# A change to a kernel

A Trainium2 kernel in raw Bass. Each change is traced through the code before it is run; then its result is given, and at the end why.

## The inputs

From the reference program:

~~~python
kernel_name = 'mk_macaron_d1_jaxref_r8_966d9e'
~~~

The reference program's inputs, by name, type and shape:

~~~text
L0_attn_hidden_states: float32 [16, 256, 128]
L0_attn_Wq: float32 [128, 128]
L0_attn_Wk: float32 [128, 128]
L0_attn_Wv: float32 [128, 128]
L0_attn_Wb: float32 [128, 4]
L0_attn_conv_q_w: float32 [128, 4]
L0_attn_conv_k_w: float32 [128, 4]
L0_attn_conv_v_w: float32 [128, 4]
L0_attn_ms_w3: float32 [128, 3]
L0_attn_ms_w15: float32 [128, 15]
L0_attn_ms_w31: float32 [128, 31]
L0_attn_kernel_mix_w: float32 [96, 32]
L0_attn_channel_mixer_w: float32 [128, 128]
L0_attn_fusion_w1: float32 [140, 256]
L0_attn_fusion_b1: float32 [256]
L0_attn_fusion_w2: float32 [256, 12]
L0_attn_fusion_b2: float32 [12]
L0_attn_o_norm_w: float32 [32]
L0_attn_Wo: float32 [128, 128]
L0_ffn_gate_w: float32 [8, 128]
L0_ffn_wi_gate: float32 [8, 512, 128]
L0_ffn_wi_up: float32 [8, 512, 128]
L0_ffn_wo: float32 [8, 128, 512]
~~~

## The kernel

This version passes the check below. Parts that the changes do not touch are left out, as marked.

~~~python
from contextlib import ExitStack
import numpy as np
import concourse.bass as bass
from concourse import mybir
F32 = mybir.dt.float32
F32R = mybir.dt.float32r
BF16 = mybir.dt.bfloat16
U32 = mybir.dt.uint32
ALU = mybir.AluOpType
ACT = mybir.ActivationFunctionType
AX = mybir.AxisListType
P = 128
BATCH, SEQ, D = 16, 256, 128
H, DH = 4, 32
CHUNK = 32
# ... lines 16 to 19 left out
NCH = SEQ // CHUNK
# ... lines 21 to 36 left out
SEQS = GRP * P // SEQ
HALVES = 2
HCH = NCH // HALVES
NH = NCH * H
# ... lines 41 to 43 left out
NGRP = NT // GRP
# ... lines 45 to 87 left out
def bc(ap, shape):
    return ap.to_broadcast(list(shape))
# ... lines 90 to 92 left out
    def sb(self, name, shape, dt=F32):
        return self.ctx.enter_context(self.nc.sbuf_tensor(name, list(shape), dt))
    def ps(self, name, shape, dt=F32):
        return self.ctx.enter_context(self.nc.psum_tensor(name, list(shape), dt))
    def sem(self, name):
        return self.ctx.enter_context(self.nc.semaphore(name))
class Raw:
# ... lines 100 to 110 left out
        self.part = m.sb("part", [P, NEAR + 3, D])
# ... lines 112 to 132 left out
    def folding(self, pool, k, folded):
# ... lines 134 to 198 left out
        pool.tensor_tensor(near[:, 0:3, :], near[:, 0:3, :], self.part[:, NEAR:, DH:D], ALU.add).then_inc(folded, 1)
# ... lines 200 to 214 left out
class Steps:
    def __init__(self, eng, sem, base=0):
        self.eng, self.sem, self.base, self.n = eng, sem, base, 0
    def done(self, ins):
        self.n += 1
        ins.then_inc(self.sem, 1)
        self.eng.wait_ge(self.sem, self.base + self.n)
# ... lines 222 to 238 left out
def mark_spots(dve, link, k, g, base, lane, by_lane, by_base, spots, marked):
# ... lines 240 to 244 left out
    dve.tensor_tensor(spots[:, :, 1, :], by_base,
                      bc(k.spots[:, S_TILE + g * GRP:S_TILE + (g + 1) * GRP].unsqueeze(2), [P, GRP, NL]),
# ... lines 247 to 256 left out
def route(nc, io, keep, raw):
    k = keep
    with ExitStack() as ctx:
        m = Memory(nc, ctx)
        sem = lambda s: m.sem("r1_" + s)
        sb = lambda s, shape, dt=F32: m.sb("r1_" + s, shape, dt)
# ... lines 263 to 323 left out
        def _(dve):
            steps = Steps(dve, chain)
            link = steps.done
# ... lines 327 to 337 left out
            def factor(g):
                dve.wait_ge(rooted, g + 1)
                link(dve.reciprocal(rstd[:, own(g)], std[:, own(g)]))
# ... lines 341 to 351 left out
            def one_hot(g):
                dve.wait_ge(ranked, g + 1)
                link(dve.tensor_tensor(
                    hot[:], bc(k.const[:, C_IOTA:C_IOTA + E].unsqueeze(1).unsqueeze(1), [P, GRP, TOPK, E]),
                    bc(index[:, :, 0:TOPK].unsqueeze(3), [P, GRP, TOPK, E]), ALU.is_equal))
# ... lines 357 to 372 left out
            def mark(g):
# ... lines 374 to 376 left out
                behind(dve, listed, g)
                mark_spots(dve, link, k, g, base[:], lane[:], by_lane[:], by_base[:], spots[:], marked)
            dve.memset(warm[:], 0.0).then_inc(warmed, 1)
            for i, eps in enumerate((LN_EPS, L2_EPS, RMS_EPS)):
# ... lines 381 to 422 left out
            dve.tensor_tensor(k.inv[:], found[:], plist[:, NL:2 * NL], ALU.add).then_inc(indexed, 1)
# ... lines 424 to 427 left out
            link(dve.reciprocal(share[:, :, 0], gap[:]))
# ... lines 429 to 431 left out
        def _(act):
# ... lines 433 to 441 left out
            def keep(g):
                for n in range(2):
                    act.wait_ge(turned, g * 2 + n + 1)
                    act.activation(xT[:, n * 512:n * 512 + 512], ptr[:, n, :], ACT.Copy).then_inc(evac, 1)
# ... lines 446 to 462 left out
        def _(pe):
            def turn(g):
                pe.wait_ge(xgot[g], 16)
                for n in range(2):
                    behind(pe, evac, 2 * g + n - 1 if g else 0)
# ... lines 468 to 471 left out
            def score(g):
# ... lines 473 to 475 left out
                behind(pe, ranked, g - 1)
# ... lines 477 to 479 left out
            def count(g):
                pe.wait_ge(counted, g + 1)
                flat = hot[:].rearrange("p a b c -> p a (b c)")
                pe.matmul(ppos[:, 0:GRP * TOPK * E], k.upper[:], flat, start=True, stop=False)
                for j in range(GRP - 1):
                    pe.matmul(ppos[:, (j + 1) * TOPK * E:GRP * TOPK * E], k.ones[:],
                              bc(flat[:, j:j + 1, :], [P, GRP - 1 - j, TOPK * E]), start=False, stop=False)
                pe.matmul(ppos[:, 0:GRP * TOPK * E], k.ones[:], bc(seen[g % 2][:], [P, GRP, TOPK * E]),
# ... lines 488 to 524 left out
            pe.wait_ge(mgot, 16 * H)
# ... lines 526 to 545 left out
def keep_clock(pe, k, bank, count):
    ident = k.const[:, C_ID:C_ID + P].bitcast(BF16)
    for _ in range(count):
        pe.matmul(bank[:, 0:2 * P], ident[:, 0:P], ident, start=True, stop=True)
def clear_part(sp, table, n, blank, done):
    flat = table.rearrange("(p r) d -> p (r d)", p=P)
    step = blank.shape[1]
    end = min((n + 1) * step, flat.shape[1])
    sp.dma_start(flat[:, n * step:end], blank[:, 0:end - n * step]).then_inc(done, 16)
def clear(sp, table, parts, blank, done):
    flat = table.rearrange("(p r) d -> p (r d)", p=P)
    size = flat.shape[1] // parts
    for n in range(parts):
        sp.dma_start(flat[:, n * size:(n + 1) * size], blank[:, 0:size]).then_inc(done, 16)
def load_expert(sp, io, w, e, got):
    sp.dma_start(w[:].rearrange("p a b -> p (a b)"), io.wexp[bass.ds(e * P, P), :]).then_inc(got, 16)
def experts(nc, io, keep, name, raw=None, spent=None):
    k = keep
    with ExitStack() as ctx:
        m = Memory(nc, ctx)
        sem = lambda s: m.sem(f"{name}_{s}")
        sb = lambda s, shape, dt=F32: m.sb(f"{name}_{s}", shape, dt)
# ... lines 568 to 578 left out
        pt, po = m.ps(f"{name}_pt", [P, 2, 512]), m.ps(f"{name}_po", [P, 2, 512])
# ... lines 580 to 626 left out
        def down_bank(tile):
            return po[:, tile % 2, 0:P]
# ... lines 629 to 696 left out
        def _(pe):
            def turn(q, part):
# ... lines 699 to 702 left out
                behind(pe, xsplit, 2 * q - 1 + part if q else 0)
# ... lines 704 to 712 left out
            def down(tile):
                q, s = divmod(tile, CT)
                par = q % 2
                if s == 0:
                    pe.wait_ge(hidden, NB * q + (NB if q < LAST else FT))
                    behind(pe, dgot[par], 16 * (q // 2))
                if q == LAST and s == 2:
                    pe.wait_ge(hidden, NB * q + NB)
                behind(pe, rready, tile - 1)
# ... lines 722 to 725 left out
            def gate_up(q, n):
                par = q % 2
                c, f = divmod(n, FT)
                behind(pe, hidden, NB * q + n - 1)
                cols = slice(c * HALF, c * HALF + HALF)
                fs = slice(f * P, f * P + P)
                for i, bank in enumerate((pg, pu)):
                    out = bank[n % 2][:, 0:HALF]
# ... lines 734 to 758 left out
        def _(act):
            def high_rows(q, part):
                act.wait_ge(turned, 2 * q + part + 1)
                cols = slice(FIRST_PART, CAP) if part else slice(0, FIRST_PART)
                act.activation(xhi[q % 2][:, cols], pt[:, part, 0:cols.stop - cols.start], ACT.Copy).then_inc(evac, 1)
            def high(q, i):
# ... lines 765 to 767 left out
                act.activation(whi[par][:, i, :], w[par][:, i, :], ACT.Copy).then_inc(rounded, 1)
# ... lines 769 to 843 left out
        def _(pool):
# ... lines 845 to 863 left out
            if raw:
# ... lines 865 to 877 left out
                assert sent == NT
# ... lines 879 to 899 left out
def behind(eng, sem, value):
    if value > 0:
        eng.wait_ge(sem, value)
def substitute(eng, link, nmat, inv, prod, first, last):
    for j in range(first, last):
        shape = [P, CHUNK - 1 - j, j + 1]
        part = prod[:, 0:shape[1] * shape[2]].rearrange("p (i c) -> p i c", i=shape[1])
        factor = nmat[:, j, j + 1:CHUNK].unsqueeze(2)
        link(eng.tensor_tensor(part, bc(inv[:, j:j + 1, 0:j + 1], shape), bc(factor, shape), ALU.mult))
        rest = inv[:, j + 1:CHUNK, 0:j + 1]
        link(eng.tensor_tensor(rest, rest, part, ALU.add))
def attention(nc, io, keep, spent):
    k = keep
    UNITS, TURNS, TERMS = 6, 8, 3
    QUARTERS, QN = 4, NCH // 4
# ... lines 915 to 917 left out
    Z_APART, Z_STACKED, Z_NEAR = 0, 1, 2
    strip = lambda i: slice(i * CHUNK, i * CHUNK + CHUNK)
    with ExitStack() as ctx:
        m = Memory(nc, ctx)
        sem = lambda s: m.sem("a_" + s)
        sb = lambda s, shape, dt=F32: m.sb("a_" + s, shape, dt)
        second = k.w[:].rearrange("p a b -> p (a b)")[:, 0:GRP * D].rearrange("p (j d) -> p j d", d=D)
        stat, mv = sb("stat", [P, GRP, 6]), sb("mv", [P, GRP, 2])
        std, rstd = sb("std", [P, GRP]), sb("rstd", [P, GRP])
        xhi, xlo = ([sb(f"x{n}{i}", [P, SEQS, XW], F32R) for i in range(2)] for n in ("hi", "lo"))
        kq = sb("kq", [P, 3, NCH, SEQS, CHUNK])
# ... lines 929 to 944 stand in the diff
        at_first = lambda begin, shape: k.first_rows[:, begin:begin + int(np.prod(shape))]
        z = [at_first(0, (NCH, SEQS, CHUNK)).rearrange("p (n s c) -> p n s c", n=NCH, s=SEQS)] \
            + [sb(f"z{i}", [P, NCH, SEQS, CHUNK])[:] for i in (1, 2)]
# ... lines 948 to 955 left out
        lg = [sb(f"lg{i}", [P, HCH * H, 3]) for i in range(2)]
        top, oss, ors = sb("ltop", [P, HCH * H]), sb("oss", [P, HCH * H]), sb("ors", [P, HCH * H])
# ... lines 958 to 971 left out
        pp = m.ps("a_pp", [P, 3, 512])
        po = m.ps("a_po", [P, 2, 512])
        pc = m.ps("a_pc", [P, 512])
        pread, pstate = pc[:, 0:P], pc[:, P:2 * P]
        oback = (pp[:, 1, :], pp[:, 2, :])
        mixback = (pp[:, 1, :], pc[:])
        chain, subchain = sem("chain"), sem("subchain")
# ... lines 979 to 982 left out
        projected, bprojected, silued, tanhed, squared, sumsq, measured = (
            sem(n) for n in ("projected", "bprojected", "silued", "tanhed", "squared", "sumsq", "measured"))
        ksquared, ksummed, krooted = (sem(n) for n in ("ksquared", "ksummed", "krooted"))
# ... lines 986 to 993 stand in the diff
        meaned, meanturned, meankept, meanlow, hidden, gelued = (
            sem(n) for n in ("meaned", "meanturned", "meankept", "meanlow", "hidden", "gelued"))
        gated, lowered, powered, mixed, sqd, summed, orooted = (
            sem(n) for n in ("gated", "lowered", "powered", "mixed", "sqd", "summed", "orooted"))
        scaled, oturned, okept, done, added = (sem(n) for n in ("scaled", "oturned", "okept", "done", "added"))
# ... lines 999 to 1001 left out
            sem(n) for n in ("gapped", "rpowered", "counted", "placed", "posread", "slotted"))
        shared, rfactored = sem("shared"), sem("rfactored")
        ranked, aside = sem("ranked"), sem("aside")
# ... lines 1005 to 1010 stand in the diff
            rows = io.token.rearrange("(n p) d -> p n d", p=P)
            sp.dma_start(second, rows[:, 0:GRP, :]).then_inc(loaded[0], 16)
            sp.wait_ge(loaded[0], 16)
# ... lines 1014 to 1019 left out
            sp.dma_start(io.out[NTOK:, :].rearrange("(n p) d -> p n d", p=P), bc(k.const[:, 0:D].unsqueeze(1), [P, 2 * CT, D])).then_inc(k.written, 16)
# ... lines 1021 to 1024 left out
            for a in range(NGRP):
# ... lines 1026 to 1031 left out
                for half in range(HALVES):
                    behind(sp, zdone, 6 * a + 3 * half - 1)
                    for done, part, stack in ((vhigh, vhi, shi), (vlow, vlo, slo)):
                        sp.wait_ge(done, 2 * a + 2)
                        for r in range(ROWS):
                            at = LAGS - 1 - NEAR - r + half * P
                            sp.dma_start(stack[r * DH:r * DH + DH, :, :].bitcast(F32),
                                         part[0:DH, :, at:at + P].bitcast(F32)).then_inc(shifted, 16)
# ... lines 1040 to 1044 left out
        def _(pool):
            def fetch(a, first=0, last=GRP):
                behind(pool, combined, a)
                for j in range(first, last):
                    gather(pool, io.rows, k.slot[:, a * GRP + j, 0:1], second[:, j, :], k.fetched)
            def in_read(g, n):
                pool.wait_ge(outs, NCH * g + n + 1)
            def in_step(g, n):
                pool.wait_ge(updated if n < NCH - 1 else outs, (7 * g + n + 1) if n < NCH - 1 else 8 * g + NCH)
            def put(r, first, last):
# ... lines 1055 to 1057 left out
                for n in range(first, last):
                    tile = r * GRP + n % GRP
                    if n < GRP:
                        scatter(pool, k, io, tile, k.queued[1])
# ... lines 1062 to 1071 stand in the diff
                for j in range(CHUNK - 1):
# ... lines 1073 to 1079 stand in the diff
                fetch(a, 0, 2)
                in_read(g, 0)
                fetch(a, 2, 4)
                in_step(g, 0)
# ... lines 1084 to 1128 left out
        def _(pe):
            ident = k.const[:, C_ID:C_ID + P]
            def turn(a):
                pe.wait_ge(normed, a + 1)
                for b in range(2):
                    behind(pe, zkept, 6 * (a - 1) + 3 - b if a else 0)
# ... lines 1135 to 1177 left out
            def scales(q, at, count):
                a, half = divmod(q, 2)
                for i in range(at, min(at + count, SCALES)):
# ... lines 1181 to 1183 left out
                    bank = 0 if kind == Z_NEAR else 1
# ... lines 1185 to 1189 left out
                    elif first and half and a + 1 < NGRP:
                        pe.wait_ge(silued, UNITS * (a + 1) + 3 + bank)
                    elif first and half:
                        pe.wait_ge(zkept, 6 * a + 3 - bank)
                    elif first:
                        pe.wait_ge(silued, UNITS * a + 6 - bank)
# ... lines 1196 to 1202 left out
                    mm = pe.matmul(pz[:, bank, :].rearrange("p (s l) -> p s l", s=SEQS), w[:, kind + lag, :],
# ... lines 1204 to 1207 left out
            def lengths(a, b):
                pe.wait_ge(squared, 2 * a + b + 1)
                if not b:
                    behind(pe, mskept, 2 * a - 1)
                for n in range(NCH):
                    mm = pe.matmul(pp[64 * b:64 * b + 64, 1, n * H:n * H + H],
                                   sq[:, n, :, :].rearrange("p s c -> p (s c)"),
                                   k.const[:, C_HEAD:C_HEAD + H], start=True, stop=True)
# ... lines 1216 to 1218 left out
            def turn_values(g, half):
                if half:
                    pe.wait_ge(vkept, 2 * g + 1)
                else:
                    behind(pe, posread, g)
                for i in range(HCH):
                    mm = pe.transpose(pp[:, 0, i * P:i * P + P], chunks(v32[:], half * HCH + i), ident)
                mm.then_inc(vturned, 1)
            def gram(a, j):
# ... lines 1228 to 1233 stand in the diff
                    n = j * QN + i
                    for s in range(SEQS):
                        at = (i * SEQS + s) * 64
                        for h in range(H):
                            mm = pe.matmul(pp[strip(h), 2, at:at + 64].rearrange("p (t c) -> p t c", t=2),
# ... lines 1239 to 1274 stand in the diff
                pe.wait_ge(stated, 7 * g + n)
                if n == 1:
# ... lines 1277 to 1282 stand in the diff
                                       start=True, stop=True)
                mm.then_inc(reads, 1)
                for s in range(SEQS):
                    at = (n % HCH * SEQS + s) * DH
                    for h in range(H):
                        pe.matmul(po[strip(h), n // HCH, at:at + DH], kq[strip(h), g % 2 * 2, n, s, :],
                                  state[strip(h), strip(s)], start=(n == HCH and s == 0), stop=False,
                                  skip_group_check=True)
            def update(g, n):
                if n:
                    pe.wait_ge(subbed, 7 * g + n)
                else:
                    pe.wait_ge(ukept, 2 * g + 1)
                    behind(pe, okept, 2 * g)
                    behind(pe, crossed, 2 * g - 1)
                if n < NCH - 1:
                    for s in range(SEQS):
                        for h in range(H):
                            mm = pe.matmul(pstate[strip(h), strip(s)], kn[g % 2][strip(h), n, s, :],
                                           u[strip(h), n, s, :], start=True, stop=True)
                    mm.then_inc(updated, 1)
                for s in range(SEQS):
                    at = (n % HCH * SEQS + s) * DH
                    for h in range(H):
                        mm = pe.matmul(po[strip(h), n // HCH, at:at + DH], loc[g % 2][strip(h), n * SEQS + s, :],
                                       u[strip(h), n, s, :], start=(n == 0 and s == 0), stop=True,
                                       skip_group_check=True)
                mm.then_inc(outs, 1)
            def turn_outputs(q):
                g, half = divmod(q, 2)
                pe.wait_ge(crossed, q + 1)
                if half and g + 1 < NGRP:
                    pe.wait_ge(masked, QUARTERS * (g + 1) + QUARTERS)
                elif half:
                    pe.wait_ge(ukept, 2 * g + 2)
# ... lines 1318 to 1324 left out
            def channels(q):
# ... lines 1326 to 1329 left out
                else:
                    behind(pe, okept, q - 1)
                    pe.wait_ge(measured, a + 1)
                for i in range(HCH):
                    for n, part in enumerate(z):
                        mm = pe.matmul(pp[:, 1, i * P:i * P + P], chunks(part, half * HCH + i), k.chan[:, n, :],
                                       start=(n == 0), stop=(n == 2))
                mm.then_inc(chaned, 1)
            def turn_means(q):
# ... lines 1339 to 1343 left out
                for i in range(HCH):
                    mm = pe.transpose(pp[0:STACK, 1, i * P:i * P + P], mean[:, i, :], ident)
                mm.then_inc(meanturned, 1)
            def hide(q, f):
# ... lines 1348 to 1355 left out
                bank = pp[:, f, :]
                at = PAD + half * P
                cols = slice(f * P, f * P + P)
                for i, (x, w) in enumerate(((xhi, k.w1_hi), (xlo, k.w1_hi), (xhi, k.w1_lo))):
                    pe.matmul(bank.rearrange("p (s l) -> p s l", s=SEQS), w[:, cols], x[g % 2][:, :, at:at + P],
                              start=(i == 0), stop=False)
                pe.matmul(bank.rearrange("p (s n c) -> p s n c", s=SEQS, n=HCH), k.w1s[:, cols], meanT[:].rearrange("p n s c -> p s n c"), start=False,
                          stop=True).then_inc(hidden, 1)
            def logits(q):
                pe.wait_ge(gelued, 2 * q + 2)
                for i in range(HCH):
                    for f in range(2):
                        mm = pe.matmul(pp[:, 0, i * NOUT:i * NOUT + NOUT], chunks(hdn[:, f, :, :, :], i), k.w2[:, f, :],
# ... lines 1369 to 1378 left out
            def output(q):
# ... lines 1380 to 1384 left out
                for s in range(SEQS):
                    mm = pe.matmul(pp[:, 0, s * P:s * P + P], oT[:, s, :, :].rearrange("p n c -> p (n c)"), k.wout[:],
                                   start=True, stop=True)
                mm.then_inc(done, 1)
            def route_turn(r, half):
# ... lines 1390 to 1396 left out
                bank = pz[:, 0, :] if r == NGRP - 1 and not half else pp[:, 0, :]
                for i in range(4):
                    mm = pe.transpose(bank[:, i * P:i * P + P], k.x[:, r * GRP + 2 * i + half, :], ident)
                mm.then_inc(rturned, 1)
            def route_score(r, first=0, last=GRP):
# ... lines 1402 to 1404 left out
                bank = po[:, 0, :] if r == NGRP - 1 else pp[:, 0, :]
                for t in range(first, last):
                    j = t % 4 * 2 + t // 4
                    mm = pe.matmul(bank[:, j * E:j * E + E], x2T[:, t * P:t * P + P], k.gate[:], start=True, stop=True)
                if last == GRP:
                    mm.then_inc(scored, 1)
            def route_count(r):
                pe.wait_ge(counted, r + 1)
                pe.wait_ge(read_scores, r + 1)
                flat = hot[:].rearrange("p a b c -> p a (b c)")
                ppos = pp[:, 0, :]
                pe.matmul(ppos[:, 0:GRP * TOPK * E], k.upper[:], flat, start=True, stop=False)
                for j in range(GRP - 1):
                    pe.matmul(ppos[:, (j + 1) * TOPK * E:GRP * TOPK * E], k.ones[:],
                              bc(flat[:, j:j + 1, :], [P, GRP - 1 - j, TOPK * E]), start=False, stop=False)
                pe.matmul(ppos[:, 0:GRP * TOPK * E], k.ones[:], bc(seen[r % 2][:], [P, GRP, TOPK * E]),
# ... lines 1421 to 1424 left out
            def stage(g):
# ... lines 1426 to 1434 left out
                    if ahead:
                        at["values"] = values(a, at["values"], share(VALUES_AT if here else VALUES_FIRST))
                def slot(f):
# ... lines 1438 to 1453 stand in the diff
                        route_count(r)
                    if ahead and f in (6, 7, 8, 9):
                        gram(a, f - 6)
# ... lines 1457 to 1467 left out
                for n in range(NCH):
# ... lines 1469 to 1474 left out
                assert not ahead or (at["keys"], at["values"]) == (KEYS, VALUES)
                assert not here or at["scales"] == SCALES
# ... lines 1477 to 1538 left out
        def _(dve):
            steps = Steps(dve, chain)
            link = steps.done
            tile = lambda a, j: k.x[:, a * GRP + j, :]
            by_head = lambda ap: ap.rearrange("p n (h d) -> p (n h) d", h=H)
# ... lines 1544 to 1565 left out
            def normalise(a, mv, std, rstd, rooted, normed, first=0, end=GRP):
                dve.wait_ge(rooted, a + 1)
                if not first:
                    link(dve.reciprocal(rstd[:], std[:]))
# ... lines 1570 to 1579 left out
            def low_values(a, unit):
                b = 1 - unit
                dve.wait_ge(vhigh, 2 * a + unit + 1)
                part = lambda ap: ap[:, 2 * b:2 * b + 2, LAGS - 1:LAGS - 1 + SEQ].rearrange("p s (n c) -> p s n c", n=NCH)
                dve.tensor_tensor(part(vlo), v32[:, :, 2 * b:2 * b + 2, :].rearrange("p n s c -> p s n c"),
                                  part(vhi), ALU.subtract).then_inc(vlow, 1)
            flat = lambda ap: ap.rearrange("p n s c -> p (n s c)")
            both = lambda ap: ap.rearrange("p a b -> p (a b)")
            def cross_keys(a):
                dve.wait_ge(silued, UNITS * a + 2)
                dve.transpose(flat(kn[a % 2][:]), flat(kq[:, 1, :, :, :])).then_inc(kkept, 1)
            def cross_values(a):
# ... lines 1592 to 1613 stand in the diff
                own = slice(j * QN * SEQS, (j + 1) * QN * SEQS)
                dve.tensor_tensor(low[:].rearrange("p e m -> p m e")[:, own, :], part(1 - a % 2),
                                  bc(bvk[:, 2, own].unsqueeze(2), lanes), ALU.mult)
# ... lines 1617 to 1628 stand in the diff
                dve.wait_ge(measured, a + 1)
# ... lines 1630 to 1643 stand in the diff
                dve.wait_ge(reads, 7 * g + n)
                now = u[:, n, :, :].rearrange("p s d -> p (s d)")
                dve.tensor_tensor(now, now, pread, ALU.subtract).then_inc(subbed, 1)
# ... lines 1647 to 1652 left out
            def cross_outputs(q):
                dve.wait_ge(outs, 4 * q + 4)
                dve.transpose(flat(oraw), po[:, q % 2, :]).then_inc(crossed, 1)
            def scale_out(q):
                g, half = divmod(q, 2)
                dve.wait_ge(returned, q + 1)
                dve.tensor_tensor(delta[half][:].rearrange("p n (h d) -> p n h d", h=H),
                                  oback[half].rearrange("p (n h d) -> p n h d", n=HCH, h=H),
                                  bc(rn[g % 2][:, half * HCH:half * HCH + HCH, :].unsqueeze(3), [P, HCH, H, DH]),
                                  ALU.mult).then_inc(oscaled, 1)
            def means(q):
# ... lines 1664 to 1667 left out
                behind(dve, meanturned, q)
                own = slice(half * HCH, half * HCH + HCH)
                for i, src in enumerate((ms[q % 3][:], delta[half][:], v[:, own, :])):
                    last = dve.tensor_reduce(mean[:, :, i * H:i * H + H],
                                             src.rearrange("p n (h d) -> p n h d", h=H), AX.X, ALU.add,
# ... lines 1673 to 1677 left out
            def low_means(q):
# ... lines 1679 to 1681 left out
                dve.scalar_tensor_tensor(part, pp[rows, 1, :], 1.0 / DH, part, ALU.mult,
                                         ALU.subtract).then_inc(meanlow, 1)
            def lower(q):
                dve.wait_ge(gated, q + 1)
                part = lg[q % 2]
                link(dve.tensor_tensor(part[:].rearrange("p (n h) b -> p n (h b)", n=HCH),
                                       pp[:, 0, 0:HCH * NOUT].rearrange("p (n b) -> p n b", n=HCH),
                                       bc(k.b2[:].unsqueeze(1), [P, HCH, NOUT]), ALU.add))
                link(dve.tensor_reduce(top[:], part[:], AX.X, ALU.max))
                dve.tensor_tensor(part[:], part[:], bc(top[:].unsqueeze(2), [P, HCH * H, 3]),
                                  ALU.subtract).then_inc(lowered, 1)
            def mixture(q):
                half = q % 2
                part = lg[q % 2]
                weight = lambda i: bc(part[:, :, i:i + 1], [P, HCH * H, DH])
# ... lines 1697 to 1699 left out
                link(dve.reciprocal(top[:], top[:]))
                link(dve.tensor_tensor(part[:], part[:], bc(top[:].unsqueeze(2), [P, HCH * H, 3]), ALU.mult))
# ... lines 1702 to 1709 left out
            def rescale(q):
                half = q % 2
                dve.wait_ge(orooted, q + 1)
                link(dve.reciprocal(ors[:], ors[:]))
                dve.tensor_tensor(by_head(delta[half][:]), by_head(delta[half][:]),
                                  bc(ors[:].unsqueeze(2), [P, HCH * H, DH]), ALU.mult).then_inc(scaled, 1)
            def add_output(q):
                g, half = divmod(q, 2)
                dve.wait_ge(done, q + 1)
                x = k.x[:, g * GRP:(g + 1) * GRP, :].rearrange("p (s f) d -> p s f d", f=HALVES)[:, :, half, :]
                dve.tensor_tensor(x, x, pp[:, 0, :].rearrange("p (s d) -> p s d", s=SEQS), ALU.add).then_inc(added, 1)
            def pick(r):
                dve.wait_ge(scored, r + 1)
                scores = po[:, 0, 0:GRP * E] if r == NGRP - 1 else pp[:, 0, 0:GRP * E]
# ... lines 1724 to 1733 left out
            def one_hot(r):
                dve.wait_ge(ranked, r + 1)
                link(dve.tensor_tensor(
                    hot[:], bc(k.const[:, C_IOTA:C_IOTA + E].unsqueeze(1).unsqueeze(1), [P, GRP, TOPK, E]),
                    bc(index[:, :, 0:TOPK].unsqueeze(3), [P, GRP, TOPK, E]), ALU.is_equal))
# ... lines 1739 to 1743 left out
            def shares(r):
# ... lines 1745 to 1747 left out
                link(dve.reciprocal(share[:, :, 0], gap[:]))
                link(dve.tensor_tensor(share[:, :, 1], share[:, :, 0], ratio[:], ALU.mult))
                dve.tensor_scalar(k.xn[:, own, D + 1:ROW], share[:], 0.5, None, ALU.mult).then_inc(shared, 1)
            def assign(r):
                own = slice(r * GRP, (r + 1) * GRP)
                dve.wait_ge(placed, r + 1)
                dve.tensor_tensor(hits[:], pp[:, 0, 0:GRP * TOPK * E].rearrange("p (a b) -> p a b", b=E),
# ... lines 1755 to 1761 left out
            def even(g, n):
# ... lines 1763 to 1771 left out
                if ahead and n == 3:
                    weights(a)
                    mask(a, 0)
                    if not here:
                        dve.wait_ge(rooted, g + 3)
                        link(dve.reciprocal(rstd[:], std[:]))
# ... lines 1778 to 1831 left out
            def stage(g):
# ... lines 1833 to 1836 left out
                for n in range(NCH):
# ... lines 1838 to 1842 left out
                    if here and n < NCH - 1:
# ... lines 1844 to 1872 left out
                    for j in range(0, GRP, 2):
                        dve.bn_stats(stat[:, j, :], tile(g, j))
                if ahead:
# ... lines 1876 to 1883 stand in the diff
                    add_output(2 * g + 1)
            for i in range(2):
                dve.memset(xhi[i][:, :, 0:PAD].bitcast(F32), 0.0)
# ... lines 1887 to 1907 left out
            link(dve.reciprocal(rrstd[:], rstd1[:]))
# ... lines 1909 to 1914 left out
        def _(act):
# ... lines 1916 to 1924 left out
            def high_rows(a, b):
                act.wait_ge(turned, 2 * a + b + 1)
                act.activation(xhi[a % 2][:, 2 * b:2 * b + 2, PAD:PAD + SEQ],
                               pz[:, b, :].rearrange("p (s l) -> p s l", s=2), ACT.Copy).then_inc(xhigh, 1)
            by_seq = lambda ap, b: ap[:, :, 2 * b:2 * b + 2, :].rearrange("p n s c -> p s n c")
            bank = lambda b: pz[:, b, :].rearrange("p (s n c) -> p s n c", s=2, n=NCH)
            def silu_keys(a, b):
                act.wait_ge(projected, UNITS * a + b + 1)
                if not b:
                    behind(act, kkept, a)
                act.activation(by_seq(kq[:, 1, :, :, :], b), bank(b), ACT.Silu).then_inc(silued, 1)
            def tanh_betas(a, b):
                act.wait_ge(bprojected, 2 * a + b + 1)
                raw = low[:].rearrange("p a b -> p (a b)").rearrange("p (n s c) -> p n s c", n=NCH, s=SEQS)
                act.activation(by_seq(raw, b), bank(b), ACT.Tanh, scale=0.5).then_inc(tanhed, 1)
            def square_keys(a):
                act.wait_ge(kkept, a + 1)
                act.activation(inv[:].rearrange("p a b -> p (a b)"), kn[a % 2][:].rearrange("p n s d -> p (n s d)"),
                               ACT.Square).then_inc(ksquared, 1)
            def root_keys(a):
                act.wait_ge(ksummed, a + 1)
                act.activation(ksum[:], ksum[:], ACT.Sqrt, bias=k.eps[:, 1:2]).then_inc(krooted, 1)
            def silu_queries(a, b):
                act.wait_ge(projected, UNITS * a + b + 3)
                part = kq[:, a % 2 * 2, :, :, :]
                act.activation(by_seq(part, b), bank(b), ACT.Silu).then_inc(silued, 1)
                act.wait_ge(silued, UNITS * a + b + 3)
                behind(act, sumsq, 2 * a + b)
                act.activation(sq[:], part[:, :, 2 * b:2 * b + 2, :], ACT.Square).then_inc(squared, 1)
            def silu_values(a, unit):
                b = 1 - unit
                act.wait_ge(projected, UNITS * a + unit + 5)
                if not unit:
                    behind(act, vready, a)
                act.activation(by_seq(v32, b), bank(b), ACT.Silu).then_inc(silued, 1)
                act.wait_ge(silued, UNITS * a + unit + 5)
                act.activation(vhi[:, 2 * b:2 * b + 2, LAGS - 1:LAGS - 1 + SEQ].rearrange("p s (n c) -> p s n c", n=NCH),
                               by_seq(v32, b), ACT.Copy).then_inc(vhigh, 1)
            def keep_values(g, half):
                act.wait_ge(vturned, 2 * g + half + 1)
                if not half:
                    behind(act, mixed, 2 * g)
                act.activation(v[:, half * HCH:half * HCH + HCH, :].rearrange("p n d -> p (n d)"), pp[:, 0, :],
                               ACT.Copy).then_inc(vkept, 1)
            def measure(a):
                act.wait_ge(sumsq, 2 * a + 2)
# ... lines 1971 to 1979 stand in the diff
                last = act.activation(z[kind][head, at:at + HCH, :, delay:], raw[:, :, :, 0:CHUNK - delay], ACT.Copy)
                if delay:
                    over = HCH - q % 2
                    last = act.activation(z[kind][head, at + 1:at + over + 1, :, 0:delay],
                                          raw[:, 0:over, :, CHUNK - delay:], ACT.Copy)
                return last
            def keep_apart(q):
                act.wait_ge(zdone, 3 * q + 1)
                behind(act, chaned, q)
                for h, delay in enumerate((0, 1, 2, NEAR)):
                    last = keep_part(q, Z_APART, h, h + 1, delay)
                last.then_inc(zkept, 1)
            def keep_stacked(q):
                act.wait_ge(zdone, 3 * q + 2)
                behind(act, chaned, q)
# ... lines 1995 to 1997 left out
            def keep_near(q):
                act.wait_ge(zdone, 3 * q + 3)
                behind(act, chaned, q)
                keep_part(q, Z_NEAR, ROWS - 1, ROWS, SPILL)
                keep_part(q, Z_NEAR, 0, ROWS - 1, 0).then_inc(zkept, 1)
            def keep_scales(q):
                act.wait_ge(chaned, q + 1)
                behind(act, mixed, q - 2)
                act.activation(ms[q % 3][:].rearrange("p n d -> p (n d)"), pp[:, 1, :], ACT.Copy).then_inc(mskept, 1)
            def keep_means(q):
                act.wait_ge(meanturned, q + 1)
                behind(act, hidden, 2 * q)
                act.activation(meanT[:].rearrange("p n s c -> p (n s c)"), pp[0:STACK, 1, :], ACT.Copy,
                               scale=1.0 / DH).then_inc(meankept, 1)
            def gelu(q, f):
                act.wait_ge(hidden, 2 * q + f + 1)
                behind(act, gated, q)
                behind(act, scored, q // 2)
                act.activation(hdn[:, f, :, :, :], pp[:, f, :].rearrange("p (s n c) -> p n s c", s=SEQS, n=HCH), ACT.Gelu,
# ... lines 2017 to 2023 left out
            def root_mix(q):
                act.wait_ge(summed, q + 1)
                act.activation(ors[:], oss[:], ACT.Sqrt, bias=k.eps[:, 2:3], scale=1.0 / DH).then_inc(orooted, 1)
            def keep_mixture(q):
                act.wait_ge(oturned, q + 1)
                behind(act, done, q)
                act.activation(oT[:].rearrange("p s n c -> p n s c"),
                               mixback[q % 2].rearrange("p (n s c) -> p n s c", n=HCH, s=SEQS),
                               ACT.Copy).then_inc(okept, 1)
# ... lines 2033 to 2035 left out
            def route_keep(r, half):
                act.wait_ge(rturned, 2 * r + half + 1)
                bank = pz[:, 0, :] if r == NGRP - 1 and not half else pp[:, 0, :]
                act.activation(x2T[:, half * 512:half * 512 + 512], bank, ACT.Copy).then_inc(revac, 1)
# ... lines 2040 to 2136 left out
class Kept:
    def __init__(self, m):
# ... lines 2139 to 2165 left out
        self.spots, self.inv = m.sb("spots", [P, S_END]), m.sb("inverse", [P, NL], U32)
# ... lines 2167 to 2197 left out
def channel_rows(w):
    rows = lambda h: w[h * DH:h * DH + DH]
# ... lines 2200 to 2203 left out
def shifted_lags(w31):
    lag = NEAR + np.arange(ROWS)[:, None] + ROWS * np.arange(ROWS)[None, :]
    return np.concatenate([w31[0:DH][:, LAGS - 1 - lag[r]] for r in range(ROWS)], axis=0)
def layouts(inputs):
    a = {n: np.asarray(v) for n, v in inputs.items()}
    at = lambda n: a["L0_attn_" + n]
    ff = lambda n: a["L0_ffn_" + n]
    wo = ff("wo").transpose(0, 2, 1).reshape(E, FT, P, D).transpose(0, 2, 1, 3).reshape(E, P, F)
    out = {
# ... lines 2213 to 2221 left out
        "mixs": np.tile(at("kernel_mix_w")[2 * DH:3 * DH], (ROWS, 1)), "ms31s": shifted_lags(at("ms_w31")),
# ... lines 2223 to 2236 left out
~~~

## The check

Each version is built for the chip and then run in the instruction-level simulator with its race detector on. The run must end, and the outputs must be finite and agree with the reference within bounds. A version can fail by a data race, a semaphore race, a deadlock, NaN or inf, wrong values, a read of memory that it has not written, or a refusal by the build. The simulator fills memory that was never written with NaN and refuses most reads of bytes that still belong to an earlier tile. The race detector takes semaphore waits and drains, with what follows from them, as order. Queue order serves between TensorE's matmuls and transposes, except in the row-tile case below; on another engine it does not order a compute instruction's write after an earlier compute instruction's read, whatever the distance. It also counts as data races, when nothing orders them, two engines on one PSUM bank and 32-partition quadrant, reads included; two matmuls from different row tiles of one tiling mode into one bank and quadrant; and two Pool instructions in which different Q7 cores both read or both write the same 16 partitions, the cores being counted from each operand's start partition. A wait on an engine's compute instruction covers its earlier compute instructions. Most reads of SBUF or PSUM bytes last written under another tensor's name are refused, padding included.

## Change 1, to the kernel above

~~~diff
--- before.py
+++ after.py
@@ -929,16 +929,15 @@
         v32 = sb("v32", [P, NCH, SEQS, CHUNK])
         vhi, vlo = (sb(f"v{n}", [P, SEQS, VW], F32R) for n in ("hi", "lo"))
         sq = sb("sq", [P, NCH, 2, CHUNK])
-        kn = [sb(f"kn{i}", [P, NCH, SEQS, DH]) for i in range(2)]
-        vh = sb("vh", [P, NCH, SEQS, DH])
+        kv = sb("kv", [P, 3, NCH, SEQS, DH])
+        kn, vh = [kv[:, 0], kv[:, 2]], kv[:, 1]
         v = sb("v", [P, NCH, D])
         root = sb("root", [P, NCH, H])
         rn = [sb(f"rn{i}", [P, NCH, H]) for i in range(2)]
         ksum, beta, bvk = sb("ksum", [P, NH]), sb("beta", [P, NH]), sb("bvk", [P, 3, NH])
         low, nmat, inv = sb("low", [P, CHUNK, NH]), sb("nmat", [P, CHUNK, CHUNK]), sb("inv", [P, CHUNK, CHUNK])
         prod = k.first_rows[:, NCH * SEQS * CHUNK:NCH * SEQS * CHUNK + CHUNK * CHUNK // 4]
-        solve_u = low[:].rearrange("p a b -> p (a b)").rearrange("p (g i) -> p g i", i=CHUNK)
-        solve_w = nmat
+        solve_by = low[:].rearrange("p a b -> p (a b)").rearrange("p (g i) -> p g i", i=CHUNK)
         loc = [sb(f"loc{i}", [P, NH, CHUNK]) for i in range(2)]
         u, wT = sb("u", [P, NCH, SEQS, DH]), sb("wT", [P, NCH, SEQS, CHUNK])
         state = sb("state", [P, SEQS * DH])
@@ -986,8 +985,8 @@
         factored, inverted = sem("factored"), sem("inverted")
         vlow, vhigh = sem("vlow"), sem("vhigh")
         kkept, vready, vturned, vkept = sem("kkept"), sem("vready"), sem("vturned"), sem("vkept")
-        grammed, masked, prepared, weighted = sem("grammed"), sem("masked"), sem("prepared"), sem("weighted")
-        usolved, ukept, wsolved, wkept = sem("usolved"), sem("ukept"), sem("wsolved"), sem("wkept")
+        grammed, masked, prepared = sem("grammed"), sem("masked"), sem("prepared")
+        solved, ukept, wkept = sem("solved"), sem("ukept"), sem("wkept")
         reads, subbed, updated, stated, outs = (sem(n) for n in ("reads", "subbed", "updated", "stated", "outs"))
         crossed, returned, oscaled = sem("crossed"), sem("returned"), sem("oscaled")
         zdone, zkept, chaned, mskept = sem("zdone"), sem("zkept"), sem("chaned"), sem("mskept")
@@ -1005,6 +1004,12 @@
         OWN = GRP // 2
         shifted, leveled = sem("shifted"), sem("leveled")
         block = ctx.enter_context(nc.Block(no_gpsimd_drain=True))
+        INVERT_STEPS = 1 + 2 * (CHUNK - 1)
+        U_AT = lambda g: 1 - g % 2
+        halves_of = lambda g, t: [bank.rearrange("p (m t c) -> p m t c", t=2, c=CHUNK)[:, :, t, :]
+                                  for bank in (pp[:, 2, :], po[:, 1, :])]
+        def blanks(a):
+            return 2 + (a - 1) * INVERT_STEPS if a else 1
         @block.sync
         def _(sp):
             sp.sem_clear(spent)
@@ -1062,10 +1067,9 @@
                     else:
                         line_up(pool, k, io, tile)
             def invert(a):
-                steps = Steps(pool, subchain, 2 + (a - 1) * 64 if a else 0)
+                steps = Steps(pool, subchain, blanks(a) - 1)
                 pool.wait_ge(ksummed, a + 1)
                 steps.done(pool.memset(inv[:], 0.0))
-                steps.done(pool.memset(inv[:].rearrange("p a b -> p (a b)")[:, 0:CHUNK * CHUNK:CHUNK + 1], 1.0))
                 if not a:
                     return
                 pool.wait_ge(factored, a + 1)
@@ -1073,7 +1077,7 @@
                     substitute(pool, steps.done, nmat, inv, prod, j, j + 1)
                     if a >= 2 and j in PUT_AT:
                         put(a - 2, PUT_AT.index(j), PUT_AT.index(j) + 1)
-                assert steps.n == 64
+                assert steps.n == INVERT_STEPS
                 pool.sem_inc(inverted, 1)
             def fetch_all(a):
                 g = a - 2
@@ -1228,6 +1232,7 @@
                 if j == 0:
                     pe.wait_ge(silued, UNITS * a + 4)
                     behind(pe, ukept, 2 * a)
+                    behind(pe, wkept, 2 * a)
                 else:
                     pe.wait_ge(masked, QUARTERS * a + j)
                 for i in range(QN):
@@ -1239,36 +1244,26 @@
                                            kq[strip(h), 1, n, s, :], kq[strip(h), a % 2:a % 2 + 2, n, s, :],
                                            start=True, stop=True)
                 mm.then_inc(grammed, 1)
-            def solve_values(g, half):
+            def solve(g, half):
                 if half:
                     pe.wait_ge(ukept, 2 * g + 1)
+                    pe.wait_ge(wkept, 2 * g + 1)
                 else:
                     pe.wait_ge(prepared, g + 1)
                     pe.wait_ge(vready, g + 1)
                     pe.wait_ge(masked, QUARTERS * g + QUARTERS)
                     behind(pe, oscaled, 2 * g)
-                for i in range(HCH):
-                    n = half * HCH + i
-                    for s in range(SEQS):
-                        at = (i * SEQS + s) * DH
-                        for h in range(H):
-                            mm = pe.matmul(pp[strip(h), 2, at:at + DH], solve_u[strip(h), n * SEQS + s, :],
-                                           vh[strip(h), n, s, :], start=True, stop=True)
-                mm.then_inc(usolved, 1)
-            def solve_keys(g, half):
-                if half:
-                    pe.wait_ge(wkept, 2 * g + 1)
-                else:
-                    pe.wait_ge(weighted, g + 1)
                     behind(pe, crossed, 2 * g)
                 for i in range(HCH):
                     n = half * HCH + i
+                    bank = po[:, 1, :] if i >= HCH // 2 else pp[:, 2, :]
                     for s in range(SEQS):
-                        at = (i * SEQS + s) * CHUNK
+                        at = (i % (HCH // 2) * SEQS + s) * 2 * DH
                         for h in range(H):
-                            mm = pe.matmul(po[strip(h), 1, at:at + CHUNK], kn[g % 2][strip(h), n, s, :],
-                                           solve_w[strip(h), n * SEQS + s, :], start=True, stop=True)
-                mm.then_inc(wsolved, 1)
+                            mm = pe.matmul(bank[strip(h), at:at + 2 * DH].rearrange("p (t c) -> p t c", t=2),
+                                           solve_by[strip(h), n * SEQS + s, :],
+                                           kv[strip(h), g % 2:g % 2 + 2, n, s, :], start=True, stop=True)
+                mm.then_inc(solved, 1)
             def read(g, n):
                 if n == 0:
                     return
@@ -1277,6 +1272,7 @@
                     pe.wait_ge(wkept, 2 * g + 1)
                 if n == HCH:
                     pe.wait_ge(wkept, 2 * g + 2)
+                    pe.wait_ge(ukept, 2 * g + 2)
                 for s in range(SEQS):
                     for h in range(H):
                         mm = pe.matmul(pread[strip(h), strip(s)], wT[strip(h), n, s, :], state[strip(h), strip(s)],
@@ -1438,16 +1434,12 @@
                     if here and not f:
                         if not g:
                             at["keys"] = keys(a, 0, KEYS_BEFORE)
-                        solve_values(g, 0)
+                        solve(g, 0)
                     large(f, 0)
-                    if here and not f:
-                        solve_keys(g, 0)
                     if behind_it and f in (1, 2):
                         route_turn(r, f - 1)
                     if here and f == 1:
-                        solve_values(g, 1)
-                    if here and f == 3:
-                        solve_keys(g, 1)
+                        solve(g, 1)
                     if behind_it and f == 4:
                         route_score(r)
                     if behind_it and f == 8:
@@ -1592,22 +1584,21 @@
                 dve.wait_ge(silued, UNITS * a + 6)
                 link(dve.transpose(flat(vh[:]), flat(v32[:])))
                 heads = vh[:].rearrange("p n s d -> p (n s) d")
-                dve.tensor_tensor(heads, heads, bc(bvk[:, 0, :].unsqueeze(2), [P, NH, DH]), ALU.mult).then_inc(vready, 1)
+                dve.tensor_tensor(heads, heads, bc(ksum[:].unsqueeze(2), [P, NH, DH]), ALU.mult).then_inc(vready, 1)
             def sum_keys(a):
                 dve.wait_ge(ksquared, a + 1)
                 dve.tensor_reduce(ksum[:], both(inv[:]).rearrange("p (m d) -> p m d", d=DH), AX.X,
                                   ALU.add).then_inc(ksummed, 1)
             def betas(a):
                 dve.wait_ge(tanhed, 2 * a + 2)
-                behind(dve, wsolved, 2 * a)
                 link(dve.transpose(both(nmat[:]), both(low[:])))
                 dve.tensor_scalar(beta[:], both(nmat[:])[:, 0:NH * CHUNK:CHUNK], 0.5, 0.5, ALU.mult, ALU.add)
             def weights(a):
                 dve.wait_ge(krooted, a + 1)
-                link(dve.reciprocal(ksum[:], ksum[:]))
-                link(dve.tensor_tensor(bvk[:, 0, :], beta[:], ksum[:], ALU.mult))
-                dve.scalar_tensor_tensor(bvk[:, 2, :], bvk[:, 0, :], -1.0, ksum[:], ALU.mult, ALU.mult)
-                link(dve.tensor_tensor(bvk[:, 1, :], bvk[:, 0, :], ksum[:], ALU.mult))
+                link(dve.reciprocal(bvk[:, 0, :], ksum[:]))
+                link(dve.tensor_tensor(bvk[:, 1, :], beta[:], bvk[:, 0, :], ALU.mult))
+                dve.scalar_tensor_tensor(bvk[:, 2, :], bvk[:, 1, :], -1.0, bvk[:, 0, :], ALU.mult, ALU.mult)
+                link(dve.tensor_tensor(bvk[:, 1, :], bvk[:, 1, :], bvk[:, 0, :], ALU.mult))
             def mask(a, j):
                 dve.wait_ge(grammed, QUARTERS * a + j + 1)
                 part = lambda t: pp[:, 2, :].rearrange("p (m t c) -> p m t c", t=2, c=CHUNK)[:, :, t, :]
@@ -1617,12 +1608,13 @@
                 dve.tensor_tensor(loc[a % 2][:, own, :], part(a % 2),
                                   bc(k.const[:, C_INC:C_INC + CHUNK].unsqueeze(1), lanes), ALU.mult).then_inc(masked, 1)
             def invert_first(first, last):
-                dve.wait_ge(subchain, 2)
                 dve.wait_ge(factored, 1)
                 substitute(dve, link, nmat, inv, prod, first, last)
                 if last == CHUNK - 1:
                     dve.sem_inc(inverted, 1)
             def factors(a):
+                dve.wait_ge(subchain, blanks(a))
+                dve.transpose(both(inv[:])[:, 0:CHUNK * CHUNK:CHUNK + 1], bvk[:, 1, :])
                 dve.wait_ge(masked, QUARTERS * a + QUARTERS)
                 dve.transpose(both(nmat[:]), both(low[:])).then_inc(factored, 1)
             def query_lengths(a):
@@ -1630,14 +1622,13 @@
                 dve.reciprocal(rn[a % 2][:], root[:])
             def prepare(a):
                 dve.wait_ge(inverted, a + 1)
-                dve.transpose(solve_u.rearrange("p g i -> p i g"), inv[:]).then_inc(prepared, 1)
-            def prepare_keys(a):
-                dve.wait_ge(prepared, a + 1)
-                dve.tensor_tensor(solve_w[:], solve_u, bc(bvk[:, 1, :].unsqueeze(2), [P, NH, CHUNK]),
-                                  ALU.mult).then_inc(weighted, 1)
+                dve.transpose(solve_by.rearrange("p g i -> p i g"), inv[:]).then_inc(prepared, 1)
             def keep_w(g, half):
-                dve.wait_ge(wsolved, 2 * g + half + 1)
-                dve.tensor_copy(flat(wT[:, half * HCH:half * HCH + HCH, :, :]), po[:, 1, :]).then_inc(wkept, 1)
+                dve.wait_ge(ukept, 2 * g + half + 1)
+                for i, part in enumerate(halves_of(g, 1 - U_AT(g))):
+                    n = half * HCH + i * (HCH // 2)
+                    last = dve.transpose(flat(wT[:, n:n + HCH // 2, :, :]), part)
+                last.then_inc(wkept, 1)
             def subtract(g, n):
                 if n in (1, HCH):
                     dve.wait_ge(ukept, 2 * g + 1 + n // HCH)
@@ -1876,8 +1867,6 @@
                     prepare(a)
                 if later:
                     low_rows(g + 2, 0)
-                if ahead:
-                    prepare_keys(a)
                 if later:
                     low_rows(g + 2, 1)
                 if here:
@@ -1971,9 +1960,11 @@
                 act.activation(root[:].rearrange("p n h -> p (n h)"), pp[:, 1, 0:NH], ACT.Sqrt,
                                bias=k.eps[:, 1:2]).then_inc(measured, 1)
             def keep_u(g, half):
-                act.wait_ge(usolved, 2 * g + half + 1)
-                act.activation(u[:, half * HCH:half * HCH + HCH, :, :].rearrange("p n s d -> p (n s d)"), pp[:, 2, :],
-                               ACT.Copy).then_inc(ukept, 1)
+                act.wait_ge(solved, 2 * g + half + 1)
+                for i, part in enumerate(halves_of(g, U_AT(g))):
+                    n = half * HCH + i * (HCH // 2)
+                    last = act.activation(u[:, n:n + HCH // 2, :, :].rearrange("p n s d -> p (n s) d"), part, ACT.Copy)
+                last.then_inc(ukept, 1)
             def keep_part(q, kind, first, end, delay):
                 head, at = slice(first * DH, end * DH), q % 2 * HCH
                 raw = pz[head, 0 if kind == Z_NEAR else 1, :].rearrange("p (s n c) -> p n s c", s=SEQS, n=HCH)
~~~

### Trace

1. The hunks in order.
 - Buffers: `kv [P,3,NCH,SEQS,DH]` replaces `kn0`, `kn1` and `vh`. `solve_w` goes, and `solve_by` is a view of `low`.
 - Semaphores: `weighted`, `usolved` and `wsolved` go; `solved` comes.
 - Helpers: `INVERT_STEPS`, `U_AT`, `halves_of` and `blanks`.
 - `invert`: the diagonal memset goes, and the step base changes.
 - `gram(a,0)` gains a `wkept` wait.
 - `solve` merges the two solves, into `pp[:,2]` and `po[:,1]`.
 - `read` gains `ukept` at n = HCH.
 - PE stage: two `solve` calls replace four calls.
 - DVE: `cross_values` scales by `ksum`; `betas` loses a wait; `weights` is rewritten within `bvk`; `invert_first` loses its `subchain` wait; `factors` writes the diagonal; `prepare` is renamed in part; `prepare_keys` goes; `keep_w` transposes two half banks.
 - ACT: `keep_u` reads two half banks.

2. Buffers. For g even, `kv[strip, 0:2]` is (kn0, vh), and `U_AT` = 1 selects vh. For g odd, `kv[strip, 1:3]` is (vh, kn1), and `U_AT` = 0 again selects vh. `keep_w` takes `1 - U_AT(g)`, which is 0 for even g and 1 for odd g: kn both times. The three old tensors held the same bytes as `kv`, so space does not grow.

3. Algebra. Previously the diagonal was 1, vh carried beta/norm, and the key solve was weighted by beta/norm². Now `ksum` stays the norm, `bvk[:,1]` = beta/norm² becomes the diagonal, and substitution adds multiples of row j to later rows. Every column c of the inverse therefore carries the factor of its own diagonal entry. With vh = v·norm the result is beta·v/norm, as before. The key result is inverse · diag · k. It now comes out with position on the partitions, and the 32×32 transposes in `keep_w` restore wT. The values agree.

4. Does the diagonal land properly? NH is 8·4 = 32, so `bvk[:,1,:]` is [128,32]. The slice `0:1024:33` has 32 places (0, 33, ..., 1023). The block transpose puts position i of unit m at partition m, place i, the same layout as nmat obtained from low. Both operands are SBUF fp32 with dims divisible by 32.

5. Step counts in `invert`. For a=0 the base is 0 and the memset makes `subchain` 1; `blanks(0)` = 1. For a=1 the base is 1 and the memset makes 2; `blanks(1)` = 2. One memset and 31·2 substitution steps are 63, so it ends at 64. For a=2, `blanks` = 65 and the base is 64, so the memset makes 65. `assert steps.n == INVERT_STEPS` holds. Pool's memset waits only for `ksummed`, then Pool waits on `factored`, while DVE waits for the memset before it raises `factored`. These lines form no cycle.

6. Is the diagonal visible before substitution? The diagonal transpose has no increment of its own, but the next DVE transpose raises `factored`, and a wait on it covers the earlier one. `invert_first` waits for `factored` 1, and it implies the `subchain` wait that was removed.

7. `solve` banks. HCH = 4. i = 0,1 go to `pp[:,2]` and i = 2,3 to `po[:,1]`. The last `at` is (1·4+3)·64 = 448, ending at 512, exactly the bank. Strip h reads rows of strip h and writes quadrant h, so different row tiles stay in different quadrants. The half-1 call waits for `ukept` and `wkept` at 2g+1, which cover both readers of both banks.

8. Could ACT and DVE read one bank together? `keep_w` waits for `ukept` at 2g+half+1, incremented by the last of the two ACT copies. The readers are thus serial. `gram(a,0)` waits for `wkept` 2a, so the bank is free of DVE when PE writes it.

9. Removed waits. `betas` had `wsolved` 2a because nmat served as solve_w. PE no longer reads nmat, so that reason has gone. `low` is still read by PE in `solve`; a wait that keeps `tanh_betas` behind those reads comes through `bprojected` and lines not fully printed, so that place stays open.

10. `weights`, line by line. First, `link(dve.reciprocal(bvk[:, 0, :], ksum[:]))` is waited. Second, `link(dve.tensor_tensor(bvk[:, 1, :], beta[:], bvk[:, 0, :], ...))` is waited. Third, `dve.scalar_tensor_tensor(bvk[:, 2, :], bvk[:, 1, :], -1.0, bvk[:, 0, :], ...)` has neither `link` nor an increment and reads `bvk[:,1]`. Fourth, `link(dve.tensor_tensor(bvk[:, 1, :], bvk[:, 1, :], bvk[:, 0, :], ...))` writes `bvk[:,1]`. Does anything order that write after the third line's read? `link` calls `wait_ge` only after its own instruction is issued. So between third and fourth stands no wait and no drain.

11. Does queue order help there? The check grants it between TensorE instructions only; on VectorE it does not order a write after an earlier read. The Trainium skill's VectorE page describes a pipeline flush after each op, yet warns that it makes no same-engine dependency safe without a semaphore; it measures read-after-write, so the check's own rule decides here. The old third line read `bvk[:,0]` and `ksum`, and the old fourth wrote `bvk[:,1]`, which the third did not touch. The overlap is new: 32 fp32 words on all 128 partitions. It occurs at every `weights(a)`, a=0 included.

12. `ksum` in `cross_values`. The value must be the rooted one. `weights` waits for `krooted`; whether `cross_values(a)` stands after it is in lines left out. The old code needed `bvk[:,0]` from `weights`, so the same place already stands behind it. The next `sum_keys` overwrites `ksum` after many linked DVE steps, and these waits cover the read.

13. Weighing. Layout, algebra, counts and banks hold up on the printed lines. The unordered overwrite of `bvk[:,1]` in `weights` is certain on every schedule, since both instructions are neighbours on one queue with no wait, and it comes in the first group. The race detector is expected to report it as a data race, before any numerical effect matters.

Verdict before the run: it fails with a data race (chance of passing: 6 in 100).

### Result

The version passed the check. It also gave the right result on a Trainium2 chip.

## Why change 1 passed

A near version failed with a data race:

~~~text
PsumBankConflict: PSUM bank conflict (core 0): Activation READ(a_pp) and the earlier DVE READ(a_pp) both use PSUM bank 4, partitions 0-31, and nothing orders them: the earlier instruction is DVE instruction #685 and engine Activation is only synchronized with DVE instructions through #684.
Prior Instruction I-9994 : DVE StreamTranspose wait:S[a_solved]>=1 out=[dt.float32@a_wT_set:[[1024, 128], [1, 256]]] in=[dt.float32@a_pp_set+1024:[[1536, 128], [64, 8], [1, 32]]] 
Current Instruction I-11116 : ACT Activation wait:S[a_solved]>=1 out=[dt.float32@a_u_set:[[1024, 128], [1, 256]]] in=[dt.float32@a_pp_set+1056:[[1536, 128], [64, 8], [1, 32]], 0, 1, 0] func=ActivationFunctionType.Copy 
~~~

From that version to this one:

~~~diff
--- before.py
+++ after.py
@@ -1439,5 +1439,5 @@
                     if behind_it and f in (1, 2):
                         route_turn(r, f - 1)
-                    if here and f == 2:
+                    if here and f == 1:
                         solve(g, 1)
                     if behind_it and f == 4:
@@ -1625,5 +1625,5 @@
                 dve.transpose(solve_by.rearrange("p g i -> p i g"), inv[:]).then_inc(prepared, 1)
             def keep_w(g, half):
-                dve.wait_ge(solved, 2 * g + half + 1)
+                dve.wait_ge(ukept, 2 * g + half + 1)
                 for i, part in enumerate(halves_of(g, 1 - U_AT(g))):
                     n = half * HCH + i * (HCH // 2)
~~~

The merged solve puts u and w side by side in one bank, so ACT and DVE now read the same banks `pp[:, 2, :]` and `po[:, 1, :]`. `keep_w` keeps them apart with `dve.wait_ge(ukept, 2 * g + half + 1)`: `ukept` rises on the last ACT copy of that half, and a wait on it covers the first copy.

The near version waited on `solved` there. The other line that differs moves `solve(g, 1)` from slot 2 to slot 1 and puts no order between the two readers of one half. Both readers could then start together: its message pairs the transpose from `a_pp_set+1024` with the ACT copy from `a_pp_set+1056`, in bank 4, partitions 0-31. The deciding rule, from the message and the PSUM skill page, is that two engines may not be in one bank and quadrant at once, reads included.

PE returns only after both readers. `solve(g, 1)` waits for `ukept` and `wkept` at 2g+1, `gram` for both at 2a, and `read` at `HCH` for both at 2g+2.

The pair in `weights` that the forecast blamed was not reported and gave right results on the chip. `bvk[:, 1, :]` is read by one DVE instruction and overwritten in place by the next, with no printed wait between. The check as worded grants no order there. The VectorE page describes a pipeline flush between ops, but adds that a next op that is not held starts earlier, and by its model nothing printed holds this one, so the flush does not explain the chip's result. What exempted the pair in the checker is not shown.

The trace in hindsight. Step 11 went wrong, and step 13 called its finding certain. The lines `dve.scalar_tensor_tensor(bvk[:, 2, :], bvk[:, 1, :], ...)` and `link(dve.tensor_tensor(bvk[:, 1, :], bvk[:, 1, :], ...))` were quoted correctly, and the missing wait is real. The step assumed that the stated rule made a report certain. It also made the VectorE page's warning wider than it is: the page warns of a same-engine read-after-write, not of every same-engine dependency. The page settles this neighbouring write after read neither for the chip nor for the checker.

Step 8 found the decisive place and closed it correctly. It named only `gram` for later reuse; on the `po[:, 1, :]` side `read` waits for `wkept` at 2g+2, which already implies `ukept` at 2g+2 because `keep_w` waits for it, so the added `pe.wait_ge(ukept, 2 * g + 2)` states that order again. The steps listed that wait but did not test it. Step 9 left the reuse of `low` open, and the pass supports no fault there. The counts 63, 64 and 65, the bank offset 448 to 512 and the scaling algebra hold on recount.

To carry over. When two results are merged into one PSUM bank and quadrant and different engines evacuate them, check that one reader is ordered after the other reader's last instruction, not merely after the matmul, and that the bank's next writer is ordered after both.
